# A change to a kernel

A Trainium2 kernel in raw Bass. Each change is traced through the code before it is run; then its result is given, and at the end why.

## The kernel

This version passes the check below. Parts that the changes do not touch are left out, as marked.

~~~python
from contextlib import ExitStack
import concourse.bass as bass
from concourse import mybir
ALU = mybir.AluOpType
ACT = mybir.ActivationFunctionType
AX = mybir.AxisListType
F32 = mybir.dt.float32
F32R = mybir.dt.float32r
U32 = mybir.dt.uint32
I32 = mybir.dt.int32
P = 128
BANK = 512
LN_EPS = 1e-5
def kernel_body(nc, x, ctx_t, wq, bq_t, wk, bk_t, wv, bv_t, wo, bo, router_w, router_b,
                                w1, b1_t, w2, b2, out):
    B, NQ, D = x.shape
    DC, NK = ctx_t.shape[1:]
    T = B * NQ
    TT = T // P
    KD = D // P
    KC = DC // P
    HEADS, HD = 16, D // 16
# ... lines 23 to 26 left out
    E, _, HID = w1.shape
# ... lines 28 to 30 left out
    CHUNKS = len(CHUNK_TILES)
    TILE0 = [sum(CHUNK_TILES[:c]) for c in range(CHUNKS)]
    KEY0 = [P * t for t in TILE0]
    KEYS = [min(NK, KEY0[c] + P * CHUNK_TILES[c]) - KEY0[c] for c in range(CHUNKS)]
# ... lines 35 to 38 left out
    HALF = P // 2
# ... lines 40 to 46 left out
    PROJ_BANKS = 3
    assert HALF_UNITS % PROJ_BANKS == 0
    HG = HID // (4 * P)
    HT = HID // P
    TOP_K = 2
    BLOCK = 2 * P
    BT = BLOCK // P
    assert T <= 2 * BLOCK
# ... lines 55 to 60 stand in the diff
    with ExitStack() as stack:
        def sb(name, shape, dt, where=stack):
            return where.enter_context(nc.sbuf_tensor(name, shape, dt))
        def sem(name):
            return stack.enter_context(nc.semaphore(name))
        ps = stack.enter_context(nc.psum_tensor("ps", [P, 8, BANK], F32))
        SCORE_BANK, PROJ_BANK, PV_BANK = 0, 4, 7
        ident = sb("ident", [P, P], F32)
        ones = sb("ones", [P, P], F32)
# ... lines 70 to 93 left out
        def place(name, shape, dt, where):
            n = 4
            for m in shape[1:]:
                n *= m
            used[0] += n
            return sb(name, shape, dt, where)
# ... lines 100 to 132 left out
        moe, used[0] = ExitStack(), 0
        w_raw = [None, place("w_raw1", [P, 2, 4, BANK], F32, moe)]
        w_hi = [place("w_hi0", [P, 2, 4, BANK], F32R, moe)]
# ... lines 136 to 145 left out
        w_hi.append(place("w_hi1", [P, 2, 4, BANK], F32R, moe))
        w_lo.append(place("w_lo1", [P, 2, 4, BANK], F32R, moe))
# ... lines 148 to 155 stand in the diff
        pad_to(LOW, "moe_pad", moe)
        acc = place("acc", [P, TT, D], F32, moe)
        w_raw[0] = place("w_raw0", [P, 2, 4, BANK], F32, moe)
        bo_bc = place("bo_bc", [P, D], F32, moe)
        stage2, at = ExitStack(), used[0]
        wo_raw = place("wo_raw", [P, KD, D], F32, stage2)
        wo_hi = place("wo_hi", [P, KD, D], F32R, stage2)
# ... lines 163 to 172 stand in the diff
        b1_sb = place("b1_sb", [P, E, HT], F32, moe)
        rb_bc = place("rb_bc", [P, E], F32, moe)
        assert used[0] <= LOW + 4 * (6 * KC * KEYS_PAD + 4 * KC * D)
        b2_sb = place("b2_sb", [E, D], F32, moe)
# ... lines 177 to 183 stand in the diff
        top = sb("top", [P, TT, 8], F32, moe)
        top_at = sb("top_at", [P, TT, 8], U32, moe)
# ... lines 186 to 189 left out
        keep = sb("keep", [P, TT, E], F32, moe)
# ... lines 191 to 193 left out
        ginv = sb("ginv", [P, TT], F32, moe)
        gates = sb("gates", [P, TT, E], F32, moe)
# ... lines 196 to 205 stand in the diff
        sums = [sb(f"sums{i}", [P, PAD + E], F32, moe) for i in range(4)]
        past = sb("past", [P, TABLE, E], F32, moe)
        past_n = sb("past_n", [P, TABLE, E], F32, moe)
# ... lines 209 to 211 left out
        base = sb("base", [P, TABLE], F32, moe)
        table_f = sb("table_f", [P, TABLE + 1], F32, moe)
        table = sb("table", [P, TABLE + 1], I32, moe)
# ... lines 215 to 220 left out
        x_loaded, wq_loaded, bias_loaded, wkv_loaded = sem("x_loaded"), sem("wq_loaded"), sem("bias_loaded"), sem("wkv_loaded")
        ctx_loaded = [sem(f"ctx_loaded{i}") for i in range(2)]
        q_loaded, wo_loaded = sem("q_loaded"), sem("wo_loaded")
# ... lines 224 to 230 stand in the diff
        q_ready, q_done = sem("q_ready"), sem("q_done")
        var_ready, sd_ready, xn_ready = sem("var_ready"), sem("sd_ready"), sem("xn_ready")
        xt_ready, xt_high, xt_split = sem("xt_ready"), sem("xt_high"), sem("xt_split")
        vector_step = sem("vector_step")
        qbd_high, qbd_ready = sem("qbd_high"), sem("qbd_ready")
        ctx_high, ctx_split = sem("ctx_high"), sem("ctx_split")
        proj_ready, proj_high, proj_split = sem("proj_ready"), sem("proj_high"), sem("proj_split")
        scores_ready, part_max, negmax_ready = sem("scores_ready"), sem("part_max"), sem("negmax_ready")
        exp_done, total_ready, rinv_ready, diag_ready = sem("exp_done"), sem("total_ready"), sem("rinv_ready"), sem("diag_ready")
        pv_added, pv_pieces, rows_taken = sem("pv_added"), sem("pv_pieces"), sem("rows_taken")
        pt_ready, pt_high, pt_split = sem("pt_ready"), sem("pt_high"), sem("pt_split")
        pv_ready, pv_taken = sem("pv_ready"), sem("pv_taken")
        wo_high, wo_split, ot_high, ot_split = sem("wo_high"), sem("wo_split"), sem("ot_high"), sem("ot_split")
        x1_product = sem("x1_product")
        rw_high, rw_split, numbers_ready = sem("rw_high"), sem("rw_split"), sem("numbers_ready")
        logits_product, negtop_ready, eg_ready = sem("logits_product"), sem("negtop_ready"), sem("eg_ready")
# ... lines 247 to 260 stand in the diff
        KEY_UNITS = [0, 1]
# ... lines 262 to 273 left out
        def units_of(s):
            half, c = (1 - s // CHUNKS) if s >= 0 else 0, s % CHUNKS
# ... lines 276 to 285 left out
        def h_cols(c):
            return slice(c % 2 * BLOCK, (c % 2 + 1) * BLOCK)
# ... lines 288 to 294 stand in the diff
            return slice(PIECE * piece, PIECE * (piece + 1))
        def three_pass(pe, acc_ap, a_hi, a_lo, b_hi, b_lo, start, stop):
            pe.matmul(acc_ap, a_hi, b_hi, start=start, stop=False)
            pe.matmul(acc_ap, a_hi, b_lo, start=False, stop=False)
            return pe.matmul(acc_ap, a_lo, b_hi, start=False, stop=stop)
        block = stack.enter_context(nc.Block())
        @block.sync
        def _(sp):
# ... lines 303 to 356 left out
            def load_w1(e, g, slot):
# ... lines 358 to 360 left out
                sp.dma_start(w_raw[slot][:, 0], src).then_inc(w1_loaded[slot], 16)
            def load_w2(e, g, slot):
                src = w2_view[e, g] if isinstance(e, int) else \
                    w2_view[bass.ds(e, 1), g].rearrange("o p j d -> (o p) j d")
                sp.dma_start(w_raw[slot][:, 1], src).then_inc(w2_loaded[slot], 16)
            load_w1(0, 0, 0)
            load_w2(0, 0, 0)
# ... lines 368 to 373 stand in the diff
                expert = sp.value_load(table[0:1, bass.ds(b, 1)], min_val=0, max_val=E - 1)
                expert_next = sp.value_load(table[0:1, bass.ds(b + 1, 1)], min_val=0, max_val=E - 1)
                for g in range(HG):
                    owner_next = expert if g + 2 < HG else expert_next
                    sp.wait_ge(w1_split, pieces_done(b, g, PIECES - 1))
# ... lines 379 to 390 stand in the diff
            nc.gpsimd.memset(qbd_hi[:].bitcast(F32), 0.0).then_inc(zeroed, 1)
            nc.gpsimd.memset(qbd_lo[:].bitcast(F32), 0.0).then_inc(zeroed, 1)
            nc.gpsimd.memset(no_query[:], 0.0).then_inc(zeroed, 1)
            nc.gpsimd.memset(ones[:], 1.0).then_inc(zeroed, 1)
            nc.gpsimd.memset(ctx_raw[(CHUNKS - 1) % 2][:, :, KEYS[-1]:KEYS_EVEN[-1]], 0.0).then_inc(zeroed, 1)
            pool.wait_ge(zeroed, 6)
            nc.gpsimd.affine_select(out=ident[:], in_=ident[:], compare_op=ALU.not_equal, fill=1.0, base=0,
                                    pattern=[[-1, P]], channel_multiplier=1).then_inc(ident_ready, 1)
# ... lines 399 to 409 left out
            def place_queries(b, g):
                for half in range(2):
                    for quad in range(HPG):
                        rows, cols = slice(HD * quad, HD * (quad + 1)), slice(NQ * (quad % 2), NQ * (quad % 2 + 1))
# ... lines 414 to 447 left out
            nc.gpsimd.iota(expert_no[:], pattern=[[1, E]], base=0, channel_multiplier=0,
                           allow_small_or_imprecise_dtypes=True).then_inc(numbers_ready, 1)
            nc.gpsimd.tensor_copy(rw_hi[:], rw_raw[:]).then_inc(rw_high, 1)
            pool.wait_ge(rw_high, 1)
            nc.gpsimd.tensor_tensor(rw_lo[:], rw_raw[:], rw_hi[:].bitcast(F32), ALU.subtract).then_inc(rw_split, 1)
            nc.gpsimd.iota(slot_no[:], pattern=[[1, BLOCK]], base=0, channel_multiplier=0,
                           allow_small_or_imprecise_dtypes=True).then_inc(numbers_ready, 1)
            nc.gpsimd.iota(block_no[:], pattern=[[1, TABLE]], base=0, channel_multiplier=0,
# ... lines 456 to 463 stand in the diff
                nc.scalar.activation(warmed[:, i:i + 1], ones[:, 0:1], fn)
# ... lines 465 to 467 left out
            nc.scalar.copy(wq_hi[:], wq_raw[:]).then_inc(wq_high, 1)
# ... lines 469 to 474 left out
            def proj_high_part(unit, n, bank):
                kind, a, c = unit
                act.wait_ge(proj_ready, n + 1)
                if kind == "keys":
                    m = KEYS_EVEN[c]
                    for i in range(2):
                        rows = slice(i * HALF, (i + 1) * HALF)
# ... lines 482 to 488 left out
            def job_high(b, s, ks):
                for k in ks:
                    n = UNIT0[s % CHUNKS] + k
                    bank = PROJ_BANK + (n % PROJ_BANKS)
# ... lines 493 to 509 left out
            def take_rows(b, s):
                act.wait_ge(pv_pieces, STEPS * b + s + 1)
                nc.scalar.copy(rinv_rows[:], ps[:, PV_BANK, 2 * P:3 * P]).then_inc(rows_taken, 1)
# ... lines 513 to 516 left out
            def step(b, s, before, last=False):
                act.wait_ge(negmax_ready, STEPS * b + s + 1)
                w = KEY0[FULL]
                nc.scalar.activation(probs[:, 0:w].rearrange("p (c k) -> p c k", c=FULL),
                                     ps[:, SCORE_BANK:SCORE_BANK + FULL, 0:KEYS[0]], ACT.Exp,
                                     bias=negmax[:, 0:1], accum_out=rowsum[:, 0:1]).then_inc(exp_done, 1)
                nc.scalar.activation(probs[:, w:NK], ps[:, SCORE_BANK + FULL, 0:KEYS[FULL]], ACT.Exp,
                                     bias=negmax[:, 0:1], accum_out=rowsum[:, 1:2]).then_inc(exp_done, 1)
                has_job = not (last and s >= CHUNKS)
                if before is not None:
                    take_rows(*before)
                if has_job:
                    job_high(b, s, range(EARLY))
                for c in range(CHUNKS):
                    act.wait_ge(pt_ready, CHUNKS * (STEPS * b + s) + c + 1)
                    n = CHUNK_TILES[c]
                    nc.scalar.copy(pt_mix[:, TILE0[c]:TILE0[c] + n, 0, :],
                                   ps[:, SCORE_BANK + c, 0:n * P].rearrange("p (t r) -> p t r", t=n)
                                   ).then_inc(pt_high, 1)
                if has_job:
                    job_high(b, s, range(EARLY, UNITS[s % CHUNKS]))
                if last and s == CHUNKS:
                    act.wait_ge(pv_taken, STEPS * (B - 1) + 1)
                    context_high(slice(0, TILES_BEFORE * P))
                if last and s == CHUNKS + 1:
                    act.wait_ge(wo_loaded, 16)
                    nc.scalar.copy(wo_hi[:], wo_raw[:]).then_inc(wo_high, 1)
# ... lines 544 to 573 left out
            warm(ACT.Exp, 3)
# ... lines 575 to 581 stand in the diff
            last.then_inc(eg_ready, 1)
            for piece in range(PIECES):
                w1_high_piece(1, piece)
# ... lines 585 to 596 stand in the diff
                act.wait_ge(b1_set, b + 1)
                is_wide = act.value_load(wide[0:1, bass.ds(b, 1)], min_val=0, max_val=1)
                with act.If(is_wide > 0):
                    for c in range(HT):
                        act.wait_ge(h_ready, HT * b + c + 1)
# ... lines 602 to 604 left out
                        last.then_inc(h_high, 1)
# ... lines 606 to 610 left out
                        elif c % 4 == 2:
# ... lines 612 to 632 stand in the diff
                                cols = slice(i * P, (i + 1) * P)
                                last = nc.scalar.activation(h[:, cols], ps[:, turned_bank(i), cols], ACT.Relu,
                                                            bias=b1_cur[:, 0, 4 * g + i:4 * g + i + 1])
# ... lines 636 to 644 stand in the diff
            def step(ins):
                steps[0] += 1
                ins.then_inc(vector_step, 1)
                dve.wait_ge(vector_step, steps[0])
# ... lines 649 to 682 left out
            def proj_low_part(unit, n, bank):
                kind, a, c = unit
# ... lines 685 to 838 left out
            step(last)
# ... lines 840 to 846 stand in the diff
            step(nc.vector.reciprocal(ginv[:], gsum[:]))
            for t in range(TT):
                last = nc.vector.tensor_scalar(gates[:, t, :], egk[:, t, :], ginv[:, t:t + 1], None, ALU.mult)
# ... lines 850 to 881 stand in the diff
                                                op0=ALU.is_gt, op1=ALU.add))
# ... lines 883 to 905 left out
            nc.vector.tensor_scalar(wide[:], left2[:], float(P), None, ALU.is_gt).then_inc(wide_ready, 1)
            gathered_low(0)
            for piece in range(PIECES):
# ... lines 909 to 930 stand in the diff
                        cols = h_cols(c)
                        dve.wait_ge(h_high, HT * b + c + 1)
                        nc.vector.tensor_tensor(h_lo[:, cols], h_f32[:, cols], h_hi[:, cols].bitcast(F32),
                                                ALU.subtract).then_inc(h_split, 1)
# ... lines 935 to 939 left out
                        elif c % 4 == 3:
# ... lines 941 to 966 stand in the diff
                                cols = slice(i * P, (i + 1) * P)
                                last = nc.vector.tensor_scalar(h[:, cols], ps[:, turned_bank(i), cols],
                                                               b1_cur[:, 0, 4 * g + i:4 * g + i + 1], 0.0, ALU.add, ALU.max)
                        last.then_inc(h_relu, 1)
                        dve.wait_ge(h_high, HT * b + 4 * g + 4)
                        dve.wait_ge(h_relu, HG * b + g + 1)
                        nc.vector.tensor_tensor(h_lo[:], h_f32[:], h_hi[:].bitcast(F32), ALU.subtract).then_inc(h_split, 4)
                        for piece in range(PIECES):
# ... lines 975 to 990 stand in the diff
                pe.wait_ge(xn_ready, n)
# ... lines 992 to 1005 left out
            def project(unit, n, bank):
                kind, a, c = unit
# ... lines 1008 to 1052 left out
            def step(b, s, before, last_batch=False):
                g, n = s // 2, STEPS * b + s
                if s % 2 == 0:
                    pe.wait_ge(qbd_ready, GROUPS * b + g + 1)
                    pe.wait_ge(proj_split, key_units_done(b, g))
                for c in range(CHUNKS):
                    if before is not None:
                        pe.wait_ge(pt_split, CHUNKS * (n - 1) + c + 1)
                    m = KEYS_EVEN[c]
                    cols = slice(KEY0[c], KEY0[c] + m)
                    pe.matmul(ps[:, SCORE_BANK + c, 0:m], qbd_hi[:, s, :], k_mix[:, s, cols], start=True, stop=False)
                    pe.matmul(ps[:, SCORE_BANK + c, 0:m], qbd_lo[:, s, :], k_mix[:, s, cols], start=False,
                              stop=True).then_inc(scores_ready, 1)
                if before is not None:
                    context(*before)
                has_job = not (last_batch and s >= CHUNKS)
                if has_job:
                    run_job(b, s, range(EARLY))
                if last_batch and s >= STEPS - 2:
                    output_projection(s - (STEPS - 2))
                for c in range(CHUNKS):
                    if c == 0 or c == FULL:
                        pe.wait_ge(exp_done, 2 * n + (1 if c == 0 else 2))
                    for i in range(CHUNK_TILES[c]):
                        r = rows_of(TILE0[c] + i)
                        key = KEY0[c] + i * P
                        last = pe.transpose(ps[0:r, SCORE_BANK + c, i * P:(i + 1) * P], probs[:, key:key + r], ident[:])
                    last.then_inc(pt_ready, 1)
                if has_job:
                    run_job(b, s, range(EARLY, UNITS[s % CHUNKS]))
                if last_batch and s == STEPS - 1:
                    output_projection(2)
# ... lines 1085 to 1100 left out
            last.then_inc(logits_product, 1)
            pe.wait_ge(logits_t_ready, 1)
# ... lines 1103 to 1124 stand in the diff
                    pe.wait_ge(h_split, HT * b + c - 1)
                cols = slice(i * P, (i + 1) * P)
                for k in range(KD):
# ... lines 1128 to 1134 stand in the diff
            def outputs(b, c, tiles):
                g, i = c // 4, c % 4
# ... lines 1137 to 1143 stand in the diff
                    last = three_pass(pe, ps[:, t, :], h_hi[:, rows], h_lo[:, rows],
# ... lines 1145 to 1224 stand in the diff
                    wide_block(b)
# ... lines 1226 to 1259 left out
~~~

## The check

Each version is built for the chip and then run in the instruction-level simulator with its race detector on. The run must end, and the outputs must be finite and agree with the reference within bounds. A version can fail by a data race, a semaphore race, a deadlock, NaN or inf, wrong values, a read of memory that it has not written, or a refusal by the build. The simulator fills memory that was never written with NaN and refuses most reads of bytes that still belong to an earlier tile. The race detector takes semaphore waits and drains, with what follows from them, as order. Queue order serves between TensorE's matmuls and transposes, except in the row-tile case below; on another engine it does not order a compute instruction's write after an earlier compute instruction's read, whatever the distance. It also counts as data races, when nothing orders them, two engines on one PSUM bank and 32-partition quadrant, reads included; two matmuls from different row tiles of one tiling mode into one bank and quadrant; and two Pool instructions in which different Q7 cores both read or both write the same 16 partitions, the cores being counted from each operand's start partition. A wait on an engine's compute instruction covers its earlier compute instructions. Most reads of SBUF or PSUM bytes last written under another tensor's name are refused, padding included.

## Change 1, to the kernel above

~~~diff
--- before.py
+++ after.py
@@ -55,6 +55,8 @@
     MAX_BLOCKS = (TOP_K * T + (E - 1) * (BLOCK - 1)) // BLOCK + 1
     TABLE = MAX_BLOCKS + 1
     q_dram = nc.dram_tensor("q_scratch", (D, T), F32, kind="Internal").ap()
+    xn_dram = nc.dram_tensor("xn_scratch", (T, D), F32, kind="Internal").ap()
+    out_flat = out.rearrange("b q d -> (b q) d")
     x_rows = x.rearrange("b q d -> (b q) d").rearrange("(t p) d -> p t d", p=P)
     out_rows = out.rearrange("b q d -> (b q) d").rearrange("(t p) d -> p t d", p=P)
     ctx_view = ctx_t.rearrange("b (c p) n -> b p c n", p=P)
@@ -148,8 +150,8 @@
         xn = place("xn", [P, TT, D], F32, moe)
         xt_hi = place("xt_hi", [P, KD, T], F32R, moe)
         xt_lo = place("xt_lo", [P, KD, T], F32R, moe)
-        sel = place("sel", [P, TT, BLOCK], F32R, moe)
-        sel_t = place("sel_t", [P, BT, T], F32R, moe)
+        sel = place("sel", [P, TT, BLOCK], F32, moe)
+        xg_raw = place("xg_raw", [P, BT, D], F32, moe)
         xg_hi = place("xg_hi", [P, KD, BLOCK], F32R, moe)
         xg_lo = place("xg_lo", [P, KD, BLOCK], F32R, moe)
         h_pre = place("h_pre", [P, BANK], F32, moe)
@@ -163,10 +165,8 @@
         wo_lo = place("wo_lo", [P, KD, D], F32R, stage2)
         stage2.close()
         used[0] = at
-        xn_hi = place("xn_hi", [P, TT, D], F32R, moe)
-        xn_lo = place("xn_lo", [P, TT, D], F32R, moe)
-        y_hi = place("y_hi", [P, BT, D], F32R, moe)
-        y_lo = place("y_lo", [P, BT, D], F32R, moe)
+        y_gated = place("y_gated", [P, BT, D], F32, moe)
+        place("stage2_rest", [P, 3 * KD - BT, D], F32, moe)
         rw_raw = place("rw_raw", [P, KD, E], F32, moe)
         rw_hi = place("rw_hi", [P, KD, E], F32R, moe)
         rw_lo = place("rw_lo", [P, KD, E], F32R, moe)
@@ -177,7 +177,13 @@
         before = place("before", [P, P], F32, moe)
         slot_no = place("slot_no", [P, BLOCK], F32, moe)
         b1_cur = sb("b1_cur", [P, 1, HT], F32, moe)
-        gate_cur = sb("gate_cur", [P, 1, TT], F32, moe)
+        who = sb("who", [P, TT, 2], F32, moe)
+        from_end = sb("from_end", [P, TT], F32, moe)
+        others = sb("others", [P, TT, E], F32, moe)
+        idx_next = sb("idx_next", [P, BT], U32, moe)
+        idx_cur = sb("idx_cur", [P, BT], U32, moe)
+        gate_next = sb("gate_next", [P, BT], F32, moe)
+        gate_cur = sb("gate_cur", [P, BT], F32, moe)
         key_cur = sb("key_cur", [P, 1, TT], F32, moe)
         logits_t = sb("logits_t", [E, T], F32, moe)
         logits = sb("logits", [P, TT, E], F32, moe)
@@ -196,10 +202,7 @@
         gates_e = sb("gates_e", [P, E, TT], F32, moe)
         gates_t = sb("gates_t", [E, T], F32, moe)
         block_no = sb("block_no", [P, TABLE], F32, moe)
-        seen = sb("seen", [P, TT + 1, E], F32, moe)
-        in_tile = sb("in_tile", [P, TT, E], F32, moe)
-        rank1 = sb("rank1", [P, TT, E], F32, moe)
-        rankk = sb("rankk", [P, TT, E], F32, moe)
+        count_sb = sb("count_sb", [P, E], F32, moe)
         rank_e = sb("rank_e", [P, E, TT], F32, moe)
         some = sb("some", [P, E], F32, moe)
         PAD = E // 2
@@ -224,7 +227,6 @@
         x1_loaded, bo_loaded, small_loaded = sem("x1_loaded"), sem("bo_loaded"), sem("small_loaded")
         w1_loaded = [sem(f"w1_loaded{i}") for i in range(2)]
         w2_loaded = [sem(f"w2_loaded{i}") for i in range(2)]
-        out_stored = sem("out_stored")
         q_stored = sem("q_stored")
         zeroed, ident_ready, psum_zeroed = sem("zeroed"), sem("ident_ready"), sem("psum_zeroed")
         wq_high, wq_split, wkv_high, wkv_split = sem("wq_high"), sem("wq_split"), sem("wkv_high"), sem("wkv_split")
@@ -247,14 +249,15 @@
         logits_t_ready, logits_turned, counts_taken = sem("logits_t_ready"), sem("logits_turned"), sem("counts_taken")
         gates_ready, gates_turned, gates_t_ready = sem("gates_ready"), sem("gates_turned"), sem("gates_t_ready")
         b2_product = sem("b2_product")
-        counts_product, table_ready, xn_high, xn_split = sem("counts_product"), sem("table_ready"), sem("xn_high"), sem("xn_split")
+        counts_product, table_ready, keep_ready = sem("counts_product"), sem("table_ready"), sem("keep_ready")
+        xn_stored, sums_stored, rows_moved = sem("xn_stored"), sem("sums_stored"), sem("rows_moved")
+        idx_product, idx_ready, xg_turned = sem("idx_product"), sem("idx_ready"), sem("xg_turned")
         wide_ready = sem("wide_ready")
         w1_high, w1_split, w2_high, w2_split = sem("w1_high"), sem("w1_split"), sem("w2_high"), sem("w2_split")
         h_relu, b1_set, gate_set, key_set, sel_ready = sem("h_relu"), sem("b1_set"), sem("gate_set"), sem("key_set"), sem("sel_ready")
-        sel_turned, sel_t_taken = sem("sel_turned"), [sem(f"sel_t_taken{i}") for i in range(BT)]
-        gather_ready, xg_high, xg_low = sem("gather_ready"), sem("xg_high"), sem("xg_low")
+        xg_high, xg_low = sem("xg_high"), sem("xg_low")
         h_ready, h_high, h_split = sem("h_ready"), sem("h_high"), sem("h_split")
-        y_ready, y_high, y_split, scatter_ready = sem("y_ready"), sem("y_high"), sem("y_split"), sem("scatter_ready")
+        y_ready = sem("y_ready")
         y_taken = sem("y_taken")
         def job_no(b, s):
             return CHUNKS + STEPS * b + s
@@ -288,7 +291,15 @@
         def rows_of(t):
             return P if t < KT - 1 else KLAST
         def turned_bank(i):
-            return 3 if i < 2 else 1
+            return 3 if i < 2 else 6
+        def hidden_bank(g):
+            return 2 if g % 2 == 0 else 7
+        def b2_bank(t):
+            return (0, 1, 6, 7)[t]
+        def rows_moved_by(b):
+            return 64 * b + 64
+        def y_taken_by(b):
+            return TT + BT * b
         def pieces_done(b, group, piece):
             return PIECES * (HG * b + group) + piece + 1
         def piece_of(piece):
@@ -368,6 +379,8 @@
             sp.wait_ge(pv_taken, STEPS * B + 1)
             load_w1(0, 1, 1)
             load_w2(0, 1, 1)
+            sp.wait_ge(xn_ready, 2 * TT)
+            sp.dma_start(xn_dram.rearrange("(t p) d -> p t d", p=P), xn[:]).then_inc(xn_stored, 16)
             sp.wait_ge(table_ready, 1)
             blocks = sp.value_load(table[0:1, TABLE:TABLE + 1], min_val=1, max_val=MAX_BLOCKS)
             with sp.Fori(0, blocks) as b:
@@ -379,12 +392,8 @@
                     load_w1(owner_next, (g + 2) % HG, g % 2)
                     sp.wait_ge(w2_split, pieces_done(b, g, PIECES - 1))
                     load_w2(owner_next, (g + 2) % HG, g % 2)
-            for i in range(2):
-                sp.wait_ge(w1_loaded[i], 16 * (HG // 2 * blocks + 1))
-                sp.wait_ge(w2_loaded[i], 16 * (HG // 2 * blocks + 1))
-            sp.wait_ge(y_taken, TT * (blocks + 1))
-            sp.dma_start(out_rows, acc[:]).then_inc(out_stored, 16)
-            sp.wait_ge(out_stored, 16)
+            sp.wait_ge(xn_stored, 16)
+            sp.wait_ge(sums_stored, 16)
         @block.gpsimd
         def _(pool):
             nc.gpsimd.memset(ident[:], 0.0).then_inc(zeroed, 1)
@@ -456,8 +465,44 @@
                            allow_small_or_imprecise_dtypes=True).then_inc(numbers_ready, 1)
             nc.gpsimd.affine_select(out=before[:], in_=ones[:], compare_op=ALU.is_gt, fill=0.0, base=0,
                                     pattern=[[1, P]], channel_multiplier=-1).then_inc(numbers_ready, 1)
-            pool.wait_ge(xn_high, 1)
-            nc.gpsimd.tensor_tensor(xn_lo[:], xn[:], xn_hi[:].bitcast(F32), ALU.subtract).then_inc(xn_split, 1)
+            nc.gpsimd.iota(who[:, :, 0], pattern=[[P, TT]], base=0, channel_multiplier=1,
+                           allow_small_or_imprecise_dtypes=True).then_inc(numbers_ready, 1)
+            nc.gpsimd.iota(from_end[:], pattern=[[P, TT]], base=1 - T, channel_multiplier=1,
+                           allow_small_or_imprecise_dtypes=True).then_inc(numbers_ready, 1)
+            def gather_rows(b, moved=None):
+                pool.wait_ge(xn_stored, 16)
+                pool.wait_ge(idx_ready, b + 1)
+                if moved is not None:
+                    pool.reg_add(moved, moved, 64)
+                for u in range(BT):
+                    nc.gpsimd.indirect_dma_start(xg_raw[:, u, :], None, xn_dram,
+                                                 bass.IndirectOffsetOnAxis(idx_next[:, u:u + 1], 0),
+                                                 bounds_check=T - 1).then_inc(rows_moved, 16)
+            def add_rows(b, moved, all_moved):
+                pool.wait_ge(sums_stored, 16)
+                pool.wait_ge(y_taken, y_taken_by(b + 1))
+                pool.wait_ge(gate_set, b + 1)
+                pool.wait_ge(rows_moved, moved)
+                pool.reg_add(all_moved, all_moved, 64)
+                for u in range(BT):
+                    nc.gpsimd.indirect_dma_start(out_flat, bass.IndirectOffsetOnAxis(idx_cur[:, u:u + 1], 0),
+                                                 y_gated[:, u, :], None, bounds_check=T - 1, compute_op=ALU.add).then_inc(rows_moved, 16)
+            gather_rows(0)
+            pool.wait_ge(y_taken, TT)
+            nc.gpsimd.dma_start(out_rows, acc[:]).then_inc(sums_stored, 16)
+            pool.wait_ge(table_ready, 1)
+            blocks = pool.value_load(table[0:1, TABLE:TABLE + 1], min_val=1, max_val=MAX_BLOCKS)
+            moved, all_moved = pool.alloc_register("moved"), pool.alloc_register("all_moved")
+            pool.reg_mov(moved, 0)
+            pool.reg_mov(all_moved, 32)
+            with pool.Fori(0, blocks) as b:
+                pool.wait_ge(xg_turned, 2 * b + 2)
+                gather_rows(b + 1, moved)
+                add_rows(b, moved, all_moved)
+            for i in range(2):
+                pool.wait_ge(w1_loaded[i], 16 * (HG // 2 * blocks + 1))
+                pool.wait_ge(w2_loaded[i], 16 * (HG // 2 * blocks + 1))
+            pool.wait_ge(rows_moved, all_moved)
         @block.scalar
         def _(act):
             def warm(fn, i):
@@ -575,7 +620,6 @@
             for k in range(KD):
                 act.wait_ge(xt_ready, KD + k + 1)
                 nc.scalar.copy(xt_hi[:, k, :], ps[:, 4 + k, :]).then_inc(xt_high, 1)
-            nc.scalar.copy(xn_hi[:], xn[:]).then_inc(xn_high, 1)
             act.wait_ge(negtop_ready, 1)
             for t in range(TT):
                 last = nc.scalar.activation(eg[:, t, :], logits[:, t, :], ACT.Exp, bias=negtop[:, t:t + 1])
@@ -585,12 +629,15 @@
             act.wait_ge(table_ready, 1)
             blocks = act.value_load(table[0:1, TABLE:TABLE + 1], min_val=1, max_val=MAX_BLOCKS)
             def gathered_high(b):
-                for k in range(KD):
-                    act.wait_ge(gather_ready, KD * b + k + 1)
-                    nc.scalar.copy(xg_hi[:, k, :], ps[:, 4 + k, 0:BLOCK]).then_inc(xg_high, 1)
-            def take_sel_t(b):
-                act.wait_ge(sel_turned, BT * b + 1)
-                nc.scalar.copy(sel_t[:, 0, :], ps[:, 6, :]).then_inc(sel_t_taken[0], 1)
+                for half in range(2):
+                    act.wait_ge(xg_turned, 2 * b + half + 1)
+                    nc.scalar.copy(xg_hi[:, 2 * half:2 * half + 2, :],
+                                   ps[:, 4 + half, :].rearrange("p (k s) -> p k s", k=2)).then_inc(xg_high, 1)
+            def gate_rows(b):
+                act.wait_ge(y_ready, BT * b + 1)
+                act.wait_ge(gate_set, b + 1)
+                act.wait_ge(rows_moved, rows_moved_by(b))
+                nc.scalar.activation(y_gated[:, 0, :], ps[:, 0, :], ACT.Identity, scale=gate_cur[:, 0:1]).then_inc(y_taken, 1)
             gathered_high(0)
             act.wait_ge(wide_ready, 1)
             with act.Fori(0, blocks) as b:
@@ -612,21 +659,16 @@
                             w2_high_piece(g + 1, 1, b)
                         elif c % 4 == 3:
                             w1_high_piece(g + 2, 0, b)
-                        if c == 0:
-                            take_sel_t(b)
                     w1_high_piece(HG + 1, 1, b)
-                    for t in range(BT):
-                        act.wait_ge(y_ready, BT * b + t + 1)
-                        nc.scalar.copy(y_hi[:, t, :], ps[:, t, :]).then_inc(y_high, 1)
+                    gathered_high(b + 1)
+                    gate_rows(b)
                 with act.Else():
                     for g in range(HG):
                         done = HT * b + 4 * g
                         act.wait_ge(h_ready, done + 2)
-                        nc.scalar.copy(h_pre[:], ps[:, 2, :]).then_inc(h_high, 2)
+                        nc.scalar.copy(h_pre[:], ps[:, hidden_bank(g), :]).then_inc(h_high, 2)
                         for piece in range(PIECES):
                             w1_high_piece(g + 2, piece, b)
-                        if g == 0:
-                            take_sel_t(b)
                         act.wait_ge(h_ready, done + 4)
                         for h in (h_f32, h_hi):
                             for i in range(2):
@@ -636,9 +678,8 @@
                         last.then_inc(h_high, 2)
                         for piece in range(PIECES):
                             w2_high_piece(g + 1, piece, b)
-                    act.wait_ge(y_ready, BT * (b + 1))
-                    nc.scalar.copy(y_hi[:, 0, :], ps[:, 0, :]).then_inc(y_high, BT)
-                gathered_high(b + 1)
+                    gathered_high(b + 1)
+                    gate_rows(b)
         @block.vector
         def _(dve):
             steps = [0]
@@ -840,7 +881,15 @@
             for t in range(TT):
                 last = nc.vector.scalar_tensor_tensor(out=keep[:, t, :], in0=expert_no[:], scalar=top_atf[:, t, 1:2],
                                                       in1=is_first[:, t, :], op0=ALU.is_equal, op1=ALU.add)
-            step(last)
+            last.then_inc(keep_ready, 1)
+            dve.wait_ge(keep_ready, 1)
+            dve.wait_ge(numbers_ready, 6)
+            nc.vector.scalar_tensor_tensor(out=others[:], in0=keep[:], scalar=1.0,
+                                           in1=from_end[:].rearrange("p (t o) -> p t o", o=1).broadcast_to([P, TT, E]),
+                                           op0=ALU.subtract, op1=ALU.mult).then_inc(vector_step, 1)
+            steps[0] += 1
+            for i in range(3):
+                nc.vector.memset(sums[i][:, 0:PAD], 0.0)
             dve.wait_ge(eg_ready, 1)
             step(nc.vector.tensor_tensor(egk[:], eg[:], keep[:], ALU.mult))
             step(nc.vector.tensor_reduce(gsum[:], egk[:], AX.X, ALU.add))
@@ -850,32 +899,48 @@
             last.then_inc(gates_ready, 1)
             dve.wait_ge(gates_ready, 1)
             step(nc.vector.tensor_copy(gates_e[:], gates[:].rearrange("p t e -> p e t")))
-            dve.wait_ge(counts_product, 2)
-            nc.vector.memset(seen[:, 0, :], 0.0)
-            nc.vector.tensor_copy(in_tile[:], ps[:, 2, TT * E:2 * TT * E].rearrange("p (t e) -> p t e", t=TT))
-            for i in range(3):
-                nc.vector.memset(sums[i][:, 0:PAD], 0.0)
-            step(nc.vector.tensor_scalar(rank1[:], ps[:, 2, 0:TT * E].rearrange("p (t e) -> p t e", t=TT), 1.0, None,
-                                         ALU.add))
-            for t in range(TT):
-                step(nc.vector.tensor_tensor(seen[:, t + 1, :], seen[:, t, :], in_tile[:, t, :], ALU.add))
-            step(nc.vector.tensor_tensor(rankk[:], rank1[:], seen[:, 0:TT, :], ALU.add))
-            step(nc.vector.tensor_tensor(rank1[:], rankk[:], keep[:], ALU.mult))
-            step(nc.vector.tensor_scalar(rank_e[:], rank1[:].rearrange("p t e -> p e t"), 1.0, None, ALU.subtract))
-            def select(b, ranks, first_rank):
+            dve.wait_ge(counts_product, 1)
+            step(nc.vector.tensor_tensor(rank_e[:], ps[:, 2, 0:TT * E].rearrange("p (t e) -> p e t", t=TT),
+                                         others[:].rearrange("p t e -> p e t"), ALU.add))
+            def select(b, ranks, first_rank, gate):
+                nc.vector.tensor_copy(who[:, :, 1], gate)
                 nc.vector.tensor_scalar(key_cur[:], ranks, first_rank, None, ALU.subtract).then_inc(key_set, 1)
                 dve.wait_ge(key_set, b + 1)
                 for t in range(TT):
                     last = nc.vector.tensor_scalar(sel[:, t, :], slot_no[:], key_cur[:, 0, t:t + 1], None, ALU.is_equal)
                 last.then_inc(sel_ready, 1)
+            def take_rows(b):
+                dve.wait_ge(idx_product, b + 1)
+                found = ps[:, 7, 0:2 * BT].rearrange("p (u i) -> p u i", i=2)
+                nc.vector.tensor_copy(idx_next[:], found[:, :, 0])
+                nc.vector.tensor_copy(gate_next[:], found[:, :, 1]).then_inc(idx_ready, 1)
+            def rows_in_use(b):
+                dve.wait_ge(idx_ready, b + 1)
+                dve.wait_ge(y_taken, y_taken_by(b))
+                dve.wait_ge(rows_moved, 64 * b + 32)
+                nc.vector.tensor_copy(idx_cur[:], idx_next[:])
+                nc.vector.tensor_copy(gate_cur[:], gate_next[:]).then_inc(gate_set, 1)
             def gathered_low(b):
-                for k in range(KD):
-                    dve.wait_ge(xg_high, KD * b + k + 1)
-                    nc.vector.tensor_copy(xg_lo[:, k, :], ps[:, 4 + k, BLOCK:2 * BLOCK]).then_inc(xg_low, 1)
-            select(0, rank_e[:, 0:1, :], 0.0)
+                for half in range(2):
+                    dve.wait_ge(xg_high, 2 * b + half + 1)
+                    nc.vector.tensor_tensor(xg_lo[:, 2 * half:2 * half + 2, :],
+                                            ps[:, 4 + half, :].rearrange("p (k s) -> p k s", k=2),
+                                            xg_hi[:, 2 * half:2 * half + 2, :].bitcast(F32), ALU.subtract
+                                            ).then_inc(xg_low, 1)
+            def gate_rows(b):
+                dve.wait_ge(y_ready, BT * b + 2)
+                dve.wait_ge(gate_set, b + 1)
+                dve.wait_ge(rows_moved, rows_moved_by(b))
+                nc.vector.tensor_scalar(y_gated[:, 1, :], ps[:, 1, :], gate_cur[:, 1:2], None, ALU.mult).then_inc(y_taken, 1)
+            def no_rows(b):
+                dve.wait_ge(rows_moved, rows_moved_by(b))
+                nc.vector.memset(y_gated[:, 1, :], 0.0).then_inc(y_taken, 1)
+            select(0, rank_e[:, 0:1, :], 0.0, gates_e[:, 0, :])
             dve.wait_ge(gates_turned, 1)
             nc.vector.tensor_copy(gates_t[:], ps[0:E, 3, :]).then_inc(gates_t_ready, 1)
-            count = seen[:, TT, :]
+            step(nc.vector.tensor_copy(count_sb[:], ps[:, 2, TT * E:(TT + 1) * E]))
+            take_rows(0)
+            count = count_sb[:]
             step(nc.vector.tensor_scalar(some[:], count, 0.0, None, ALU.is_gt))
             step(nc.vector.memset(some[:, 0:1], 1.0))
             step(nc.vector.scalar_tensor_tensor(out=sums[0][:, PAD:], in0=count, scalar=float(BLOCK), in1=some[:],
@@ -909,22 +974,19 @@
                 w2_low_piece(0, piece)
             for t in range(TT):
                 dve.wait_ge(b2_product, t + 1)
-                nc.vector.tensor_tensor(acc[:, t, :], ps[:, t, :], acc[:, t, :], ALU.add).then_inc(y_taken, 1)
+                nc.vector.tensor_tensor(acc[:, t, :], ps[:, b2_bank(t), :], acc[:, t, :], ALU.add).then_inc(y_taken, 1)
             dve.wait_ge(table_ready, 1)
+            dve.wait_ge(wide_ready, 1)
             blocks = dve.value_load(table[0:1, TABLE:TABLE + 1], min_val=1, max_val=MAX_BLOCKS)
             for piece in range(PIECES):
                 w1_low_piece(1, piece)
-            def take_sel_t(b):
-                dve.wait_ge(sel_turned, BT * b + 2)
-                nc.vector.tensor_copy(sel_t[:, 1, :], ps[:, 7, :]).then_inc(sel_t_taken[1], 1)
             def select_next(b):
                 expert_next = dve.value_load(table[0:1, bass.ds(b + 1, 1)], min_val=0, max_val=E - 1)
-                select(b + 1, rank_e[:, bass.ds(expert_next, 1), :], base[:, bass.ds(b + 1, 1)])
+                select(b + 1, rank_e[:, bass.ds(expert_next, 1), :], base[:, bass.ds(b + 1, 1)],
+                       gates_e[:, bass.ds(expert_next, 1), :].rearrange("p o t -> p (o t)"))
             with dve.Fori(0, blocks) as b:
                 expert = dve.value_load(table[0:1, bass.ds(b, 1)], min_val=0, max_val=E - 1)
                 nc.vector.tensor_copy(b1_cur[:], b1_sb[:, bass.ds(expert, 1), :]).then_inc(b1_set, 1)
-                dve.wait_ge(y_taken, TT * (b + 1))
-                nc.vector.tensor_copy(gate_cur[:], gates_e[:, bass.ds(expert, 1), :]).then_inc(gate_set, 1)
                 is_wide = dve.value_load(wide[0:1, bass.ds(b, 1)], min_val=0, max_val=1)
                 with dve.If(is_wide > 0):
                     for c in range(HT):
@@ -941,26 +1003,26 @@
                             w2_low_piece(g + 1, 1, b)
                         elif c % 4 == 0 and c > 0:
                             w1_low_piece(g + 2, 0, b)
-                        if c == 1:
-                            take_sel_t(b)
+                        if c == 4:
+                            rows_in_use(b)
+                            select_next(b)
                         if c == HT // 2:
-                            select_next(b)
+                            take_rows(b + 1)
                     w1_low_piece(HG + 1, 0, b)
                     w1_low_piece(HG + 1, 1, b)
                     dve.sem_inc(h_relu, HG)
-                    for t in range(BT):
-                        dve.wait_ge(y_high, BT * b + t + 1)
-                        nc.vector.tensor_tensor(y_lo[:, t, :], ps[:, t, :], y_hi[:, t, :].bitcast(F32),
-                                                ALU.subtract).then_inc(y_split, 1)
+                    gathered_low(b + 1)
+                    gate_rows(b)
                 with dve.Else():
                     for g in range(HG):
                         if g > 0:
                             for piece in range(PIECES):
                                 w2_low_piece(g, piece, b)
-                        if g == 0:
-                            take_sel_t(b)
-                        if g == 2:
+                        if g == 1:
+                            rows_in_use(b)
                             select_next(b)
+                        if g == 3:
+                            take_rows(b + 1)
                         dve.wait_ge(h_ready, HT * b + 4 * g + 4)
                         for h in (h_f32, h_hi):
                             for i in range(2, 4):
@@ -975,16 +1037,8 @@
                             w1_low_piece(g + 2, piece, b)
                     for piece in range(PIECES):
                         w2_low_piece(HG, piece, b)
-                    dve.wait_ge(y_high, BT * (b + 1))
-                    nc.vector.tensor_tensor(y_lo[:, 0, :], ps[:, 0, :], y_hi[:, 0, :].bitcast(F32),
-                                            ALU.subtract).then_inc(y_split, BT)
-                gathered_low(b + 1)
-                dve.wait_ge(gate_set, b + 1)
-                for t in range(TT):
-                    dve.wait_ge(scatter_ready, TT * b + t + 1)
-                    bank = t if t < 2 else 2 + t
-                    nc.vector.scalar_tensor_tensor(out=acc[:, t, :], in0=ps[:, bank, :], scalar=gate_cur[:, 0, t:t + 1],
-                                                   in1=acc[:, t, :], op0=ALU.mult, op1=ALU.add).then_inc(y_taken, 1)
+                    no_rows(b)
+                    gathered_low(b + 1)
         @block.tensor
         def _(pe):
             def turn(src, bank0, n):
@@ -1103,22 +1157,35 @@
             for t in range(TT):
                 last = pe.transpose(ps[:, 1, t * E:(t + 1) * E], logits_t[:, t * P:(t + 1) * P], ident[0:E, 0:E])
             last.then_inc(logits_turned, 1)
+            pe.wait_ge(numbers_ready, 6)
+            pe.wait_ge(keep_ready, 1)
+            pe.matmul(ps[:, 2, 0:TT * E], before[:], keep[:].rearrange("p t e -> p (t e)"), start=True, stop=False)
+            for t in range(1, TT):
+                pe.matmul(ps[:, 2, t * E:TT * E], ones[:], keep[:, 0:TT - t, :].rearrange("p t e -> p (t e)"),
+                          start=False, stop=(t == TT - 1))
+            for t in range(TT):
+                last = pe.matmul(ps[:, 2, TT * E:(TT + 1) * E], ones[:], keep[:, t, :], start=(t == 0), stop=(t == TT - 1))
+            last.then_inc(counts_product, 1)
             pe.wait_ge(gates_ready, 1)
-            pe.wait_ge(numbers_ready, 4)
-            for i, m in enumerate([before, ones]):
-                pe.matmul(ps[:, 2, i * TT * E:(i + 1) * TT * E], m[:], keep[:].rearrange("p t e -> p (t e)"), start=True,
-                          stop=True).then_inc(counts_product, 1)
             for t in range(TT):
                 last = pe.transpose(ps[0:E, 3, t * P:(t + 1) * P], gates[:, t, :], ident[:])
             last.then_inc(gates_turned, 1)
-            def gather(b, ks=range(KD)):
+            def find_rows(b):
                 pe.wait_ge(sel_ready, b + 1)
-                for k in ks:
-                    for i, part in enumerate([xn_hi, xn_lo]):
-                        for t in range(TT):
-                            last = pe.matmul(ps[:, 4 + k, i * BLOCK:(i + 1) * BLOCK], part[:, t, k * P:(k + 1) * P],
-                                             sel[:, t, :], start=(t == 0), stop=(t == TT - 1))
-                    last.then_inc(gather_ready, 1)
+                for u in range(BT):
+                    for t in range(TT):
+                        last = pe.matmul(ps[:, 7, 2 * u:2 * u + 2], sel[:, t, u * P:(u + 1) * P], who[:, t, :],
+                                         start=(t == 0), stop=(t == TT - 1))
+                last.then_inc(idx_product, 1)
+            def turn_rows(b, moved):
+                pe.wait_ge(rows_moved, moved)
+                for half in range(2):
+                    for k in range(2):
+                        for u in range(BT):
+                            d = slice((2 * half + k) * P, (2 * half + k + 1) * P)
+                            last = pe.transpose(ps[:, 4 + half, k * BLOCK + u * P:k * BLOCK + (u + 1) * P],
+                                                xg_raw[:, u, d], ident[:])
+                    last.then_inc(xg_turned, 1)
             def hidden(b, c):
                 g, i = c // 4, c % 4
                 if c >= 2:
@@ -1128,7 +1195,7 @@
                     if i == 0:
                         pe.wait_ge(w1_split, pieces_done(b, g, k // PIECE))
                     if c == 0:
-                        pe.wait_ge(xg_low, KD * b + k + 1)
+                        pe.wait_ge(xg_low, 2 * b + k // 2 + 1)
                     last = three_pass(pe, ps[:, 2 + c % 2, 0:BLOCK], w_hi[g % 2][:, 0, k, cols], w_lo[g % 2][:, 0, k, cols],
                                       xg_hi[:, k, :], xg_lo[:, k, :], k == 0, k == KD - 1)
                 last.then_inc(h_ready, 1)
@@ -1137,7 +1204,7 @@
                 pe.wait_ge(w2_split, pieces_done(b, g, i // PIECE))
                 pe.wait_ge(h_split, HT * b + c + 1)
                 if c == 0:
-                    pe.wait_ge(y_taken, TT * (b + 1))
+                    pe.wait_ge(y_taken, y_taken_by(b))
                 for t in range(tiles):
                     first = c % 2 * BLOCK + t * P if tiles == BT else i * P
                     rows = slice(first, first + P)
@@ -1145,80 +1212,55 @@
                                       w_hi[g % 2][:, 1, i, :], w_lo[g % 2][:, 1, i, :], c == 0, c == HT - 1)
                     if c == HT - 1:
                         last.then_inc(y_ready, 1 if t < tiles - 1 else BT - t)
-            def scatter(b, tiles):
-                for t in range(TT):
-                    bank = t if t < 2 else 2 + t
-                    if t == 0:
-                        pe.wait_ge(y_split, BT * (b + 1))
-                    if t == 2:
-                        pe.wait_ge(xg_low, KD * (b + 1) + 2)
-                    rows = slice(t * P, (t + 1) * P)
-                    for u in range(tiles):
-                        pe.matmul(ps[:, bank, :], sel_t[:, u, rows], y_hi[:, u, :], start=(u == 0), stop=False)
-                        last = pe.matmul(ps[:, bank, :], sel_t[:, u, rows], y_lo[:, u, :], start=False,
-                                         stop=(u == tiles - 1))
-                    last.then_inc(scatter_ready, 1)
-            pe.wait_ge(xn_split, 1)
-            gather(0)
+            find_rows(0)
             pe.wait_ge(gates_t_ready, 1)
             for t in range(TT):
-                pe.matmul(ps[:, t, :], gates_t[:, t * P:(t + 1) * P], b2_sb[:], start=True,
+                if t == TT - 1:
+                    pe.wait_ge(idx_ready, 1)
+                pe.matmul(ps[:, b2_bank(t), :], gates_t[:, t * P:(t + 1) * P], b2_sb[:], start=True,
                           stop=True).then_inc(b2_product, 1)
+            turn_rows(0, 32)
             pe.wait_ge(table_ready, 1)
             blocks = pe.value_load(table[0:1, TABLE:TABLE + 1], min_val=1, max_val=MAX_BLOCKS)
-            pe.wait_ge(y_taken, TT)
             pe.wait_ge(wide_ready, 1)
-            def turn_sel(b):
-                for u in range(BT):
-                    for t in range(TT):
-                        last = pe.transpose(ps[:, 6 + u, t * P:(t + 1) * P], sel[:, t, u * P:(u + 1) * P].bitcast(F32),
-                                            ident[:])
-                    last.then_inc(sel_turned, 1)
-            def gather_next(b, ks):
-                for i in range(BT):
-                    pe.wait_ge(sel_t_taken[i], b + 1)
-                gather(b + 1, ks)
             def wide_block(b):
                 hidden(b, 0)
-                turn_sel(b)
                 for c in range(1, HT):
                     hidden(b, c)
+                    if c == HT // 2:
+                        find_rows(b + 1)
                     outputs(b, c - 1, BT)
+                turn_rows(b + 1, rows_moved_by(b))
                 outputs(b, HT - 1, BT)
-                gather_next(b, range(KD))
-                scatter(b, BT)
             def hidden_group(b, g):
-                if g > 0:
-                    pe.wait_ge(h_high, HT * b + 4 * g - 2)
+                if g == 3:
+                    pe.wait_ge(idx_ready, b + 2)
                 for k in range(KD):
                     pe.wait_ge(w1_split, pieces_done(b, g, k // PIECE))
                     if g == 0:
-                        pe.wait_ge(xg_low, KD * b + k + 1)
-                    last = three_pass(pe, ps[:, 2, :], xg_hi[:, k, 0:P], xg_lo[:, k, 0:P], w_hi[g % 2][:, 0, k, :],
+                        pe.wait_ge(xg_low, 2 * b + k // 2 + 1)
+                    last = three_pass(pe, ps[:, hidden_bank(g), :], xg_hi[:, k, 0:P], xg_lo[:, k, 0:P], w_hi[g % 2][:, 0, k, :],
                                       w_lo[g % 2][:, 0, k, :], k == 0, k == KD - 1)
                 last.then_inc(h_ready, 2)
             def turn_hidden(b, g):
                 pe.wait_ge(h_high, HT * b + 4 * g + 2)
-                if g == 0:
-                    pe.wait_ge(y_taken, TT * (b + 1))
                 for i in range(4):
                     cols = slice(i * P, (i + 1) * P)
                     last = pe.transpose(ps[:, turned_bank(i), cols], h_pre[:, cols], ident[:])
                 last.then_inc(h_ready, 2)
             def narrow_block(b):
                 hidden_group(b, 0)
-                turn_sel(b)
                 turn_hidden(b, 0)
                 for g in range(1, HG):
                     hidden_group(b, g)
+                    if g == 2:
+                        find_rows(b + 1)
                     for i in range(4):
                         outputs(b, 4 * (g - 1) + i, 1)
                     turn_hidden(b, g)
-                gather_next(b, range(KD - 1))
+                turn_rows(b + 1, rows_moved_by(b))
                 for i in range(4):
                     outputs(b, 4 * (HG - 1) + i, 1)
-                gather_next(b, range(KD - 1, KD))
-                scatter(b, 1)
             with pe.Fori(0, blocks) as b:
                 is_wide = pe.value_load(wide[0:1, bass.ds(b, 1)], min_val=0, max_val=1)
                 with pe.If(is_wide > 0):
~~~

### Trace

1. Hunks in order.
- `xn_dram` and `out_flat` are added.
- `sel` becomes F32. `xg_raw` replaces `sel_t`. `y_gated` and `stage2_rest` replace `xn_hi/xn_lo/y_hi/y_lo`.
- Small tiles come in: `who, from_end, others, idx_*, gate_next, count_sb`. Four rank tiles go.
- Semaphores `keep_ready, xn_stored, sums_stored, rows_moved, idx_*, xg_turned` replace the scatter ones.
- `turned_bank` is 3/6, `hidden_bank` 2/7, `b2_bank` 0,1,6,7.
- SP stores `xn`. Pool gathers rows, stores `acc` and accumulates rows into `out`.
- ACT and DVE gate the outputs. DVE builds ranks and indices.
- PE finds rows, transposes them, and loses gather and scatter.

2. Layout. `sel` keeps its bytes. `sel_t` was BT·T words and `xg_raw` is BT·D. T is 512 (four tiles fill a bank in `gates_t`), and D is 512 (`acc[:, t, :]` is one bank), so both are 4096 B. The old four tiles took 4+4+2+2 = 12 rows of D. The new take 2 + (3·4−2) = 12. Later addresses stay put. `y_gated` covers part of `wo_raw`, is written before it is read, and the wo readers end long before. `stage2_rest` is never read.

3. Can two slots of one accumulating DMA name the same row? The Trainium skill's DMA page says a repeated index keeps only one addend. `others` is (keep−1)·(t+1−T): 0 for a kept token, T−1−t for an unkept one. With r kept tokens before it, an unkept token gets r+T−1−t = K + (unkept tokens after it). The ranks are a permutation of 0..511. A block at base 0 or 256 therefore fills all 256 slots with distinct tokens, the unkept ones with gate 0. No repeat occurs, and u=0 and u=1 hit disjoint rows.

4. Prefix matmuls in bank 2. `before` starts columns 0:4E. Then t=1..3 add `ones`·keep[0:4−t] at column tE, so tile j gains keep[j−1], keep[j−2], and so on: a correct prefix. The totals at 4E:5E start afterwards. That clears bits, not data, and the first group is finished. `rank_e` has one PSUM input and one SBUF input, which is legal. `others` raises `vector_step` without a wait, but `steps[0] += 1` makes the next `step` wait for it.

5. `numbers_ready`: expert_no, slot_no, block_no and before make 4; who and from_end make 6. Both waits ask for 6. `who[:, :, 1]` is written in `select` before `sel_ready`, so PE sees it.

6. `rows_moved`. gather 0 gives 32, and each trip adds 32 (gather b+1) and 32 (add b). Trip 0: `moved` 64 = 32+32. Trip 1: 128 = 32+64+32. At the end `all_moved` is 32+64·blocks, equal to the total. Could a mix of increments meet a wait early?
- `rows_in_use(b)` waits 64b+32. gather b+1 needs `idx_ready` b+2, which DVE raises later, so at most 64b+32 has been issued.
- `rows_moved_by(b)` = 64b+64 is everything issued, as add b itself waits `moved`.
- `turn_rows(0, 32)`: gather 1 needs `xg_turned` 2, raised after it.

Every wait is for the full issued total.

7. `y_taken`: 4 from b2, then ACT 1 and DVE 1 per block. `y_taken_by(b)` = 4+2b. ACT's gate of block b needs `gate_set` b+1, which follows DVE's own wait for 4+2b. The narrow path raises `y_ready` by 2 at once, `no_rows` supplies the DVE count, and ACT's wait for 2b+1 is met.

8. Same-engine write after read on DVE.
- `key_cur`, `sel` and `who` in select b+1: `idx_product` b+1 follows PE's `sel_ready`, which follows the sel instructions.
- `gate_next` is read in `rows_in_use(b)` and rewritten in `take_rows(b+1)`. The wait on `idx_product` b+2 comes from PE after `sel_ready` b+2, later than that read.
- `idx_next` is also read by gather b, covered by 64b+32.
- `idx_cur` is read by add b−1, covered by the same wait. `gate_cur` is covered by `y_taken_by(b)`.

9. Bank 6, with the waits `pe.wait_ge(y_taken, TT)` and the one in `turn_hidden` gone. Does `turn_hidden(0,0)` write bank 6 while DVE still reads the b2 tile t=2? It waits `h_high` 2, from ACT's h_pre copy. ACT passed `act.wait_ge(b1_set, b + 1)` first, and DVE raises `b1_set` inside the loop after its b2 adds. Ordered.

Bank 7 for `hidden_group(0,1)` follows in PE order. In a wide first block, `find_rows(1)` waits `sel_ready` 2, also after the adds, and outputs into 0 and 1 wait `y_taken` 4. b2's bank 7 waits `idx_ready` 1.

10. Bank 7 in a narrow block. Group 1 is read by ACT, and `turn_hidden(b,1)` waits for that. `find_rows(b+1)` comes at g=2. Group 3 waits `idx_ready` b+2. Bank 2 of group 2 is safe because `turn_hidden(b,0)` waited `h_high`. Bank 6 is read by DVE, and `outputs` waits `h_split` before the next turn.

11. Banks 4 and 5. `turn_rows(b+1)` comes after hidden b, which waited `xg_low` 2b+2; DVE reads after `xg_high`, so both readers are done. `xg_hi` and `xg_lo` are rewritten after `xg_turned`, behind all hidden matmuls of b. `xg_raw` is refilled after `xg_turned` 2b+2.

12. Deadlock? The narrow g=3 wait needs DVE's `take_rows(b+1)`, after w2_low_piece(3). Its ACT half follows `turn_hidden(b,2)`, already issued. In a wide block DVE selects at c=4 and takes at HT/2. PE's `find_rows` follows hidden HT/2, so the `h_high` that DVE met first is available. Since g=3 is used and HG is handled in pairs, HT is at least 16 and HT/2 exceeds 4. Pool's add b−1 depends on nothing from PE's trip b. At start-up: select 0, find_rows, take_rows, gather 0, turn_rows, gathered_high, then b2 adds. This has no cycle.

13. `y_gated` rewrites wait `rows_moved_by(b)`, which includes add b−1; add b waits `y_taken_by(b+1)` and the moved total. The store of `acc` waits `y_taken` TT, and adds wait `sums_stored`. Accumulating DMAs of successive blocks are split by `moved`. Accumulation is on GpSimd, as the DMA page requires. The two adds of one block are unordered, yet their rows are disjoint by step 3. A detector that took all of `out_flat` as touched would object, and nothing printed settles that.

14. SP's `xn_ready` wait for 2·TT: the increments stand in left-out lines, so the count cannot be confirmed. Final waits: SP on both stores, Pool on weights and `all_moved`. The extra gather's rows are only read, within bounds or index 0.

15. Weighing. No certain fault was met. The riskiest new access is the pair of accumulating writes into `out`, closed by the permutation that `others` makes and by `pool.wait_ge(rows_moved, moved)`. What remains is the detector's view of that pair and the unseen `xn_ready` count. The forecast is a pass.

Verdict before the run: it passes the check (chance of passing: 72 in 100).

### Result

The version passed the check. It also gave the right result on a Trainium2 chip.

## Why change 1 passed

A near version failed with a data race:

~~~text
RaceCondition: Single-core race (core 0)
WRITE(rw_raw) without proper synchronization with prior op WRITE(wo_raw) that updates wo_loaded to 16, but this WRITE only waited on wo_loaded >= 0. Both are SDMA packets (numbered per (queue, engine) ring, over the whole run, in the order their producers registered them): prior is packets on HWDGE queue of SP (qSPDynamicHW) engines 0,1,2,3,4,5,6,7,8,9,10,11,12,13,14,15 (#86 on engine 0); current is packets on HWDGE queue of SP (qSPDynamicHW) engines 0,1,2,3,4,5,6,7,8,9,10,11,12,13,14,15 (#89 on engine 0): same ring (engine 0), but no packet from #86 up to (not including) #89 carries DMB or WB [cut]
[cut]
~~~

From that version to this one (the hunks that bear on the fault; 6 others are left out):

~~~diff
--- before.py
+++ after.py
@@ -167,4 +167,5 @@
         used[0] = at
         y_gated = place("y_gated", [P, BT, D], F32, moe)
+        place("stage2_rest", [P, 3 * KD - BT, D], F32, moe)
         rw_raw = place("rw_raw", [P, KD, E], F32, moe)
         rw_hi = place("rw_hi", [P, KD, E], F32R, moe)
~~~

The easiest break is in the space below `rw_raw`. `stage2.close()` and `used[0] = at` let later tiles reuse the bytes of `wo_raw`, `wo_hi` and `wo_lo`, which take 3·KD = 12 rows of D. The old `xn_hi`, `xn_lo`, `y_hi`, `y_lo` took 4+4+2+2 = 12, so `rw_raw` began past all three. The new `y_gated` takes only BT = 2. `place("stage2_rest", [P, 3 * KD - BT, D], F32, moe)` adds the other 10, which nothing uses, and `rw_raw` stays where it was.

The near version lacks that line. There `rw_raw` begins at row 2, inside `wo_raw` (rows 0 to 3). Its message names this pair: WRITE(rw_raw) against WRITE(wo_raw), the later one having waited only for `wo_loaded >= 0`, both on SP's queue. The two load lines are left out, but the message gives their order and the missing wait. The rule comes from the message and from the Trainium skill's DMA page: one queue does not order the writes of two DMAs; a wait on the first one's completion semaphore does. `y_gated` itself may overlap `wo_raw`, because it is written only in the block loop: by the two `gate_rows` after `y_ready`, and by `no_rows` after a wait on `rows_moved`. The other differing lines do not enter this message. What the near version would do on a chip is not run.

The trace in hindsight. The forecast was right. Step 2 decided it: it counted 12 rows on both sides and concluded "Later addresses stay put". It did not say what that protects, the unguarded `rw_raw` load, and step 15 ranked the two accumulating writes as riskier. Step 2's "Later addresses stay put" holds only for the tiles up to `b1_cur`: `who` and the other new small tiles shift `key_cur`, `logits_t` and what follows, which does no harm here. The result settles step 13's doubt, as the detector accepts the two adds, and step 14's, as the `xn_ready` wait for 2·TT is met. Step 14 rested on left-out lines. Step 12 inferred "HT is at least 16" from the use of `g == 3`, since HID is not printed. Step 2's "the wo readers end long before" quoted no line.

To carry over. When smaller tiles replace others in a region reused after `used[0] = at`, recount where each later tile starts, and check whether a DMA into it is issued without a wait on the load of the old tile beneath.
